# A change to a kernel

A Trainium2 kernel in raw Bass. Each change is traced through the code before it is run; then its result is given, and at the end why.

## The kernel

This version passes the check below. Parts that the changes do not touch are left out, as marked.

~~~python
from contextlib import ExitStack
import concourse.bass as bass
from concourse import mybir
F32 = mybir.dt.float32
F32R = mybir.dt.float32r
BF16 = mybir.dt.bfloat16
I32 = mybir.dt.int32
ALU = mybir.AluOpType
ACT = mybir.ActivationFunctionType
AX = mybir.AxisListType
ds = bass.ds
P = 128
BANK = 512
LN_EPS = 1e-5
LOWEST = -3.0e38
def moe_gnn_kernel(nc, x, adj, wgcn1, bgcn1, wgcn12, bgcn12, wg0, bg0, w1_0, b1_0, w2_0, b2_0, gamma, beta,
                   wgnn, wg1, w1_1, b1_1, w2_1, b2_1, out):
    N, D = x.shape
    KD = D // P
    NT = N // P
    WIDE = 512
    NB = N // WIDE
    UB = WIDE // P
    H = w1_0.shape[2]
    HC = H // P
# ... lines 26 to 32 left out
    W1, B1, W2, B2 = [w1_0, w1_1], [b1_0, b1_1], [w2_0, w2_1], [b2_0, b2_1]
    HB = H // BANK
    HCB = HC // HB
    adjT_d = nc.dram_tensor("adjT_d", [N, N], F32, kind="Internal").ap()
    xn_d = nc.dram_tensor("xn_d", [N, D], F32, kind="Internal").ap()
    y_d = [nc.dram_tensor(f"y{l}_d", [2 * N, D], F32, kind="Internal").ap() for l in range(2)]
    ctx = ExitStack()
    with ctx:
        base = ((nc.sbuf_base + 63) // 64) * 64
        top = [base]
        def sb(name, shape, dt, at=None):
            size = 1
            for s in shape[1:]:
                size *= s
            size *= 2 if dt == BF16 else 4
            off = top[0] if at is None else at
            t = nc.alloc_sbuf_tensor_at(name, shape, dt, offset=off)
            end = (off + size + 63) // 64 * 64
            if at is None:
                top[0] = end
            return t, end
        def lasting(name, shape, dt):
            return sb(name, shape, dt)[0]
        R = lasting("R", [P, NT, D], F32)
        ident = lasting("ident", [P, P], F32)[:]
        before = lasting("before", [P, P], BF16)
# ... lines 59 to 65 left out
        half = lasting("half", [P, NT], F32)
# ... lines 67 to 69 left out
        dis = lasting("dis", [P, 2, NT], F32)
        deg = lasting("deg", [P, 2, NT], F32)
        stats = lasting("stats", [P, UB, 6], F32)
        mvb = lasting("mvb", [P, UB, 2], F32)
        mv = lasting("mv", [P, NT, 2], F32)
        vare = lasting("vare", [P, NT], F32)
        rstd = lasting("rstd", [P, NT], F32)
        L = lasting("L", [P, NT, EMAX], F32)
        gate = lasting("gate", [P, 2, NT], F32)
# ... lines 79 to 82 left out
        shared = top[0]
        cur = [shared]
        def in_set(name, shape, dt):
            t, cur[0] = sb(name, shape, dt, at=cur[0])
            return t
# ... lines 88 to 90 left out
        RING = [2, 2, 4]
# ... lines 92 to 98 left out
        STG = 4
# ... lines 100 to 102 left out
        cur[0] = gnn_end
# ... lines 104 to 107 left out
        cur[0] = gnn_end - 2 * KD * D * 4 - 2 * KD * WIDE * 4
# ... lines 109 to 113 left out
        cur[0] = shared
        raw1 = in_set("raw1", [P, KD, H], F32)
        raw2 = in_set("raw2", [P, HC, D], F32)
        XN = in_set("XN", [P, NT, D], F32)
        w1hi = in_set("w1hi", [P, 2, KD, H], F32R)
        w1lo = in_set("w1lo", [P, 2, KD, H], F32R)
        w2hi = in_set("w2hi", [P, 2, HC, D], F32R)
        w2lo = in_set("w2lo", [P, 2, HC, D], F32R)
# ... lines 122 to 124 left out
        cur[0] = shared + NT * N * 4
        b1_bc = in_set("b1_bc", [P, 4, H], F32)
        b2_bc = in_set("b2_bc", [P, 4, D], F32)
# ... lines 128 to 132 left out
        gb_bc = in_set("gb_bc", [P, 2, D], F32)
        assert cur[0] <= gnn_end
        cur[0] = shared + NT * N * 4
# ... lines 136 to 159 left out
        Arhs2 = in_set("Arhs2", [P, NT, 2, TMAX], BF16)
        F_sb = in_set("F_sb", [P, 2, TMAX], F32)
        sl = in_set("sl", [P, 4, TMAX], F32)
# ... lines 163 to 171 stand in the diff
        cur[0] = shared + (KD * H + HC * D) * 4 + NT * D * 4
        U_sb = in_set("U_sb", [P, 2, D], F32)
# ... lines 174 to 185 stand in the diff
                names[name] = ctx.enter_context(nc.semaphore(name))
            return names[name]
        class Chain:
            def __init__(self, eng, sem, start=0):
                self.eng, self.sem, self.start, self.n = eng, sem, start, 0
            def done(self, ins):
                ins.then_inc(self.sem, 1)
                self.n += 1
                self.eng.wait_ge(self.sem, self.start + self.n)
        def step_apart(eng):
            eng.sem_inc(S("apart_pool" if eng is nc.gpsimd or "Gp" in type(eng).__name__ else "apart_dve"), 1)
        def per_token(ap, n):
            return ap.unsqueeze(2).to_broadcast([P, ap.shape[1], n])
        adjT_tiles = adjT_d.rearrange("(j p) i -> p j i", p=P)
        x_tiles = x.rearrange("(t p) d -> p t d", p=P)
        xn_tiles = xn_d.rearrange("(t p) d -> p t d", p=P)
        out_tiles = out.rearrange("(t p) d -> p t d", p=P)
        y_tiles = [y.rearrange("(k t p) d -> p t k d", p=P, k=2) for y in y_d]
# ... lines 204 to 206 left out
        def _(sp):
# ... lines 208 to 210 left out
            bc = lambda row, n: row.rearrange("(a n) -> a n", a=1).to_broadcast([P, n])
# ... lines 212 to 226 left out
            sp.wait_ge(S("xlo1"), NB)
            sp.dma_start(R[:], x_tiles).then_inc(S("x_again"), 16)
            for l in range(2):
                sp.sem_inc(S(f"xn_out{l}"), 16)
            sp.wait_ge(S("xn_out_ready0"), 1)
            sp.dma_start(xn_tiles[:, 0:UB, :], xnb[:]).then_inc(S("xn_out0"), 16)
            with sp.Fori(1, NB) as ib:
                sp.wait_ge(S("xn_out_ready0"), ib + 1)
                sp.dma_start(xn_tiles[:, ds(ib * UB, UB), :], xnb[:]).then_inc(S("xn_out0"), 16)
            def expert_loads(l):
# ... lines 237 to 272 stand in the diff
            GPB = NT // SJ
            def stream(ib, q, s):
                sp.dma_start(strm[s][:], adjT_tiles[:, q * SG * SJ + s * SJ:q * SG * SJ + (s + 1) * SJ,
                                                    ds(ib * WIDE, WIDE)]).then_inc(S(f"strm_in{s}"), 16)
# ... lines 277 to 282 left out
            with sp.Fori(1, NB) as ib:
# ... lines 284 to 287 left out
                sp.wait_ge(S("xn_out_ready1"), ib)
                sp.dma_start(xn_tiles[:, ds((ib - 1) * UB, UB), :], xnb[:]).then_inc(S("xn_out1"), 16)
# ... lines 290 to 301 stand in the diff
            c.done(pool.memset(ident, 0.0))
            c.done(pool.affine_select(out=ident, in_=ident, compare_op=ALU.not_equal, fill=1.0, base=0,
                                      pattern=[[-1, P]], channel_multiplier=1))
            c.done(pool.memset(half[:], -0.5))
            pool.sem_inc(S("consts"), 1)
# ... lines 307 to 325 left out
            with pool.Fori(0, NT // STG) as i:
                pool.wait_ge(S("deg_ready"), i + 1)
                step_apart(pool)
                four = ds(i * STG, STG)
                for dst, src in ((dis[:, 0, four], deg[:, 0, four]), (dis[:, 1, four], deg[:, 1, four]),
                                 (rstd[:, four], vare[:, four])):
                    pool.tensor_tensor(dst, src, half[:, 0:STG], ALU.pow).then_inc(S("dis"), 1)
            def residual(p, l):
                def self_loop(ib, j):
# ... lines 335 to 338 left out
                    part = strm[s][:, j % SJ, (j % UB) * P:(j % UB + 1) * P]
                    pool.tensor_tensor(part, part, loops[:, ds(ib + (NB - 1 - j // UB), 1), :].rearrange("p a n -> p (a n)"),
                                       ALU.add).then_inc(S("looped"), 1)
                def add(ib, u):
                    tile = R[:, ds(UB * ib + u, 1), :].rearrange("p a d -> p (a d)")
                    pool.wait_ge(S(f"u_sb{p}"), UB * ib + u + 3)
                    if p == 1:
                        pool.wait_ge(S("const_in"), 16 * 5)
                    step_apart(pool)
                    pool.tensor_tensor(tile, tile, bgcn_bc[:, 1, :] if p == 1 else U_sb[:, u % 2, :],
                                       ALU.add).then_inc(S(f"res{p}"), 1)
                def sigma(ib):
                    pool.wait_ge(S(f"vare{l}"), ib + 1)
                    step_apart(pool)
                    pool.tensor_tensor(rstd[:, ds(UB * ib, UB)], vare[:, ds(UB * ib, UB)], half[:, 0:UB],
                                       ALU.pow).then_inc(S(f"rstd{l}"), 1)
                def block_end(ib):
                    for u in range(UB):
                        add(ib, u)
                    sigma(ib)
                if p == 1:
# ... lines 360 to 371 stand in the diff
                        self_loop(ib, j)
                        if 6 <= j < 6 + UB:
                            add(ib - 1, j - 6)
                        if j == 12:
                            sigma(ib - 1)
                block_end(NB - 1)
            def expert_moves(l):
                E, T = EXPERTS[l], TILES[l]
                def gather(t):
# ... lines 381 to 383 left out
                    pool.indirect_dma_start(xg[:], None, xn_d, bass.IndirectOffsetOnAxis(idx_use[:, 0:1], 0),
                                            bounds_check=N - 1, oob_is_err=True).then_inc(S(f"xg_in{l}"), 16)
# ... lines 386 to 398 left out
                def split2_dyn(e, q):
                    slot = ds((e + 1) % 2, 1)
                    pool.wait_ge(S(f"w2_hi{l}"), 2 * (e + 1) + q + 1)
                    step_apart(pool)
                    pool.tensor_tensor(w2lo[:, slot, 4 * q:4 * q + 4, :].rearrange("p a c d -> p (a c) d"),
                                       raw2[:, 4 * q:4 * q + 4, :],
                                       w2hi[:, slot, 4 * q:4 * q + 4, :].rearrange("p a c d -> p (a c) d").bitcast(F32),
                                       ALU.subtract).then_inc(S(f"w2_split{l}"), 1)
                def tile(t, second=False):
                    if second:
                        next_gather(t)
                        split2_dyn(0, 0)
                        scatter(t - 1, first=True)
# ... lines 412 to 417 left out
                        split2_dyn(e, 0)
                    scatter(t - 1)
# ... lines 420 to 425 stand in the diff
                pool.wait_ge(S(f"xg_in{l}"), 16)
                pool.wait_ge(S(f"xt_done{l}"), 1)
# ... lines 428 to 430 left out
                with pool.Fori(2, SURE[l]) as t:
                    tile(t)
                with pool.Fori(SURE[l], T) as t:
# ... lines 434 to 439 left out
                pool.wait_ge(S(f"y_out{l}"), 16 * (t + 1))
                pool.wait_ge(S(f"xg_in{l}"), 16 * (t + 3))
# ... lines 442 to 451 stand in the diff
        def _(act):
            with act.Fori(0, NT) as r:
                for q in range(4):
                    act.wait_ge(S("at_psum"), 4 * r + q + 1)
                    act.activation(AT[:, 4 * q:4 * q + 4, ds(r * P, P)],
                                   PS[:, 4 + q, :].rearrange("p (j i) -> p j i", j=4), ACT.Copy).then_inc(S("at_copied"), 1)
            def split_x(p, src, q):
# ... lines 459 to 466 stand in the diff
                act.wait_ge(S("wg_in"), 16 * (p + 1))
                act.activation(Whi[:], Wraw[:], ACT.Copy).then_inc(S("whi"), 1)
            def gnn(p, mid_before=None):
                src_x = XN if p == 2 else R
                def steps(ib, mid=None):
                    for j in range(NT):
                        if p == 2:
                            act.wait_ge(S("looped"), NT * ib + j + 1)
                        if p == 1 and mid is first_mid and j < RING[0]:
                            act.wait_ge(S("a_free0"), NT * NB + j + 1)
                        act.wait_ge(S(f"a_free{p}"), NT * ib + j + 1)
                        src = strm[(j // SJ) % SG][:, j % SJ, :] if p == 2 else \
                            AT[:, j, ds(ib * WIDE, WIDE)]
                        act.activation(Ahis[p][:, j % RING[p], :], src, ACT.Copy).then_inc(S(f"ahi{p}"), 1)
                        if mid is not None:
                            mid(j)
                def split_g(ib, d):
# ... lines 484 to 488 left out
                    act.activation(Ghi[:, d, :], PS[:, ds((ib % 2) * KD + d, 1), :].rearrange("p a n -> p (a n)"),
                                   ACT.Copy).then_inc(S(f"ghi{p}"), 1)
                def relu(ib, u):
                    act.wait_ge(S(f"u_sb{p}"), UB * ib + u + 3)
                    tile = R[:, ds(UB * ib + u, 1), :].rearrange("p a d -> p (a d)")
                    act.activation(tile, tile, ACT.Relu,
                                   scale=dis[:, 0, ds(UB * ib + u, 1)]).then_inc(S(f"res{p}"), 1)
                def gate_in(l, ib, h):
                    act.wait_ge(S(f"xt_psum{l}"), 2 * ib + h + 1)
                    act.activation(xnT[:, h, :], PS[:, XT_PS[h], :], ACT.Copy).then_inc(S(f"xnT{l}"), 1)
# ... lines 499 to 506 left out
                                gate_in(p - 1, ib, h)
                    return mid
# ... lines 509 to 516 stand in the diff
                steps(0, first_mid)
# ... lines 518 to 538 stand in the diff
                    act.wait_ge(S(f"xt_done{l}"), t + 1)
                    act.activation(xThi[:], PS[:, XG_PS, 0:KD * P].rearrange("p (k t) -> p k t", k=KD),
                                   ACT.Copy).then_inc(S(f"x_hi{l}"), 1)
                def tile(t, first=False):
                    if first:
# ... lines 544 to 552 left out
                    if first:
# ... lines 554 to 557 left out
                    for b in range(HB):
                        act.wait_ge(S(f"ht_done{l}"), HB * t + b + 1)
                        act.activation(hThi[:, b * HCB:(b + 1) * HCB, :],
                                       PS[:, HT_PS[b], :].rearrange("p (c t) -> p c t", c=HCB),
                                       ACT.Copy).then_inc(S(f"h_hi{l}"), 1)
                    if first:
# ... lines 564 to 567 left out
                    else:
                        with act.If(opens == 1):
                            for k in range(1, KD):
                                split1_dyn(e, k)
                            act.wait_ge(S(f"y_done{l}"), t)
# ... lines 573 to 583 stand in the diff
                    tile(t)
                with act.Fori(SURE[l], T) as t:
                    used = act.value_load(table[0:1, 2, ds(t, 1)], min_val=0, max_val=1)
                    with act.If(used == 1):
                        tile(t)
                    act.nop()
# ... lines 590 to 602 stand in the diff
            experts(1, ACT.Gelu)
        @block.vector
        def _(dve):
            def norm_stats(src, u, sem, start):
                ch = Chain(dve, sem, start)
                step_apart(dve)
                ch.done(dve.bn_stats(stats[:, u, :], src))
                step_apart(dve)
                ch.done(dve.bn_aggr(mvb[:, u, :], stats[:, u, :]))
            dve.wait_ge(S("x_in"), 16)
            with dve.Fori(0, NT // STG) as i:
                turn = (2 * STG + 3) * i
                for u in range(STG):
                    T = i * STG + u
                    norm_stats(R[:, ds(T, 1), :].rearrange("p a d -> p (a d)"), u, S("stat0"), turn + 2 * u)
                    dve.wait_ge(S(f"stage_in{u}"), 16 * (i + 1))
                    dve.tensor_reduce(deg[:, 0, ds(T, 1)], stage[u][:], AX.X, ALU.add).then_inc(S(f"stage_read{u}"), 1)
                four = ds(i * STG, STG)
# ... lines 621 to 628 left out
                for u in range(STG):
                    T = i * STG + u
                    tile = R[:, ds(T, 1), :].rearrange("p a d -> p (a d)")
                    ins = dve.tensor_scalar(tile, tile, mvb[:, u, 0:1], rstd[:, ds(T, 1)], ALU.subtract, ALU.mult)
                ins.then_inc(S("x_scaled0"), 1)
            dve.wait_ge(S("x_scaled0"), NB)
            def split_x(p, src, q):
                dve.wait_ge(S(f"xhi{p}"), q + 1)
                dve.tensor_tensor(Xlo[:, UB * q:UB * q + UB, :], src[:, UB * q:UB * q + UB, :],
                                  Xhi[:, UB * q:UB * q + UB, :].bitcast(F32), ALU.subtract).then_inc(S(f"xlo{p}"), 1)
# ... lines 639 to 641 left out
            def gnn(p, mid_before=None):
                l = p - 1
                src_x = XN if p == 2 else R
                def steps(ib, mid=None):
                    for j in range(NT):
                        dve.wait_ge(S(f"ahi{p}"), NT * ib + j + 1)
                        src = strm[(j // SJ) % SG][:, j % SJ, :] if p == 2 else \
# ... lines 649 to 657 left out
                def project(ib, u):
# ... lines 659 to 662 left out
                    if p < 2:
# ... lines 664 to 666 left out
                        ins = dve.scalar_tensor_tensor(tile, up, dis[:, 0, ds(T, 1)], tile if p else bgcn_bc[:, 0, :],
                                                       ALU.mult, ALU.add)
                    else:
                        ins = dve.tensor_scalar(U_sb[:, u % 2, :], up, dis[:, 1, ds(T, 1)], 0.0, ALU.mult, ALU.max)
# ... lines 671 to 678 left out
                def normalise(ib, h):
                    if h == 0:
                        dve.wait_ge(S(f"rstd{l}"), ib + 1)
                    for u in (2 * h, 2 * h + 1):
                        ins = dve.tensor_scalar(xnb[:, u, :], R[:, ds(UB * ib + u, 1), :].rearrange("p a d -> p (a d)"),
                                                mvb[:, u, 0:1], rstd[:, ds(UB * ib + u, 1)],
                                                ALU.subtract, ALU.mult)
                    if h == 1:
                        ins.then_inc(S(f"xn_out_ready{l}"), 1)
# ... lines 688 to 700 left out
                            normalise(ib, j - 12)
                    return mid
# ... lines 703 to 710 stand in the diff
                steps(0, first_mid)
                with dve.Fori(1, NB) as ib:
                    steps(ib, after(ib - 1))
                return after(NB - 1)
            def router(l):
                E, T = EXPERTS[l], COLS[l]
                c = Chain(dve, S(f"route{l}"))
# ... lines 718 to 720 left out
                first_of = dec[:, EMAX - E:EMAX].unsqueeze(1).to_broadcast([P, NT, E])
                dve.wait_ge(S(f"lg_psum{l}"), NB)
                logits = PS[:, LG_PS, 0:NT * E].rearrange("p (t e) -> p t e", t=NT)
                op(dve.tensor_tensor(Lg, logits, bg_bc[:, 0:E].unsqueeze(1).to_broadcast([P, NT, E]), ALU.add)
# ... lines 725 to 757 left out
                for k, (B, A) in enumerate(((Brow, Arhs), (Brow2, Arhs2))):
# ... lines 759 to 763 left out
                    ins = dve.tensor_scalar(A[:, :, 1, 0:T], Acol[:, :, 0:T], pid[:, 0:1], None, ALU.mult)
# ... lines 765 to 780 left out
                op(dve.tensor_tensor(gate[:, 1, :], e2[:], zrec[:], ALU.mult))
                if l == 1:
                    op(dve.tensor_tensor(gsum[:], gate[:, 0, :], gate[:, 1, :], ALU.add))
                    op(dve.tensor_scalar(gsum[:], gsum[:], 1e-6, None, ALU.add))
                    op(dve.reciprocal(zrec[:], gsum[:]))
                    op(dve.tensor_tensor(gate[:], gate[:], zrec[:].unsqueeze(1).to_broadcast([P, 2, NT]), ALU.mult))
                dve.wait_ge(S(f"inv_out{l}"), 1)
                op(dve.tensor_copy(F_sb[:, :, 0:T], PS[:, SLOT_PS, 0:2 * T].rearrange("p (a t) -> p a t", a=2)))
                op(dve.scalar_tensor_tensor(sl[:, 0, 0:T], F_sb[:, 0, 0:T], float(P), F_sb[:, 1, 0:T], ALU.mult, ALU.add))
                op(dve.tensor_scalar(sl[:, 1, 0:T], F_sb[:, 0, 0:T], 0.0, 4.0 * N, ALU.is_equal, ALU.mult))
                op(dve.scalar_tensor_tensor(idx[:, 1, 0:T], sl[:, 0, 0:T], float(-P), sl[:, 1, 0:T], ALU.add, ALU.add))
                op(dve.tensor_scalar(sl[:, 2, 0:T], F_sb[:, 0, 0:T], NT + 0.5, -float(N), ALU.is_gt, ALU.mult))
                op(dve.scalar_tensor_tensor(sl[:, 3, 0:T], sl[:, 0, 0:T], float(-P), sl[:, 2, 0:T], ALU.add, ALU.add))
                op(dve.tensor_scalar(idx[:, 0, 0:T], sl[:, 3, 0:T], 0.0, None, ALU.max))
# ... lines 795 to 803 stand in the diff
                                      w1hi[:, ds((e + 1) % 2, 1), k, :].rearrange("p a h -> p (a h)").bitcast(F32),
                                      ALU.subtract).then_inc(S(f"w1_split{l}"), 1)
                def x_lo(t):
                    dve.wait_ge(S(f"x_hi{l}"), t + 1)
                    dve.tensor_tensor(xTlo[:], PS[:, XG_PS, 0:KD * P].rearrange("p (k t) -> p k t", k=KD),
                                      xThi[:].bitcast(F32), ALU.subtract).then_inc(S(f"x_lo{l}"), 1)
                def add_b2(t, slot, first=False):
                    dve.wait_ge(S(f"y_done{l}"), t + 1)
                    if not first:
                        dve.wait_ge(S(f"y_out{l}"), 16 * t)
                    dve.tensor_tensor(y_sb[:], PS[:, Y_PS, 0:D], b2_bc[:, ds(slot, 1), :].rearrange("p a d -> p (a d)"),
                                      ALU.add).then_inc(S(f"y_ready{l}"), 1)
                def tile(t, first=False, second=False):
                    if first:
                        e = 0
                    else:
                        e = dve.value_load(table[0:1, 0, ds(t, 1)], min_val=0, max_val=E - 1)
                        e_before = dve.value_load(table[0:1, 0, ds(t - 1, 1)], min_val=0, max_val=E - 1)
# ... lines 822 to 827 stand in the diff
                    x_lo(t + 1)
                    if first:
                        split1_dyn(0, 0)
                    else:
                        with dve.If(opens == 1):
                            split1_dyn(e, 0)
                        add_b2(t - 1, e_before % 4, first=second)
                    for b in range(HB):
                        dve.wait_ge(S(f"h_hi{l}"), HB * t + b + 1)
                        dve.tensor_tensor(hTlo[:, b * HCB:(b + 1) * HCB, :],
                                          PS[:, HT_PS[b], :].rearrange("p (c t) -> p c t", c=HCB),
                                          hThi[:, b * HCB:(b + 1) * HCB, :].bitcast(F32),
                                          ALU.subtract).then_inc(S(f"h_lo{l}"), 1)
                    if first:
                        for k in range(1, KD):
                            split1_dyn(0, k)
                    else:
                        with dve.If(opens == 1):
# ... lines 846 to 858 stand in the diff
                with dve.Fori(2, SURE[l]) as t:
                    tile(t)
                with dve.Fori(SURE[l], T) as t:
                    used = dve.value_load(table[0:1, 2, ds(t, 1)], min_val=0, max_val=1)
                    with dve.If(used == 1):
                        tile(t)
# ... lines 865 to 925 stand in the diff
            experts(1)
            combine1()
        @block.tensor
        def _(pe):
            pe.wait_ge(S("consts"), 1)
            for p in range(3):
                pe.sem_inc(S(f"a_free{p}"), RING[p])
                pe.sem_inc(S(f"u_done{p}"), 1)
                pe.sem_inc(S(f"u_sb{p}"), 2)
                pe.sem_inc(S(f"res{p}"), 2)
            def transposes(i, u, first):
                pe.wait_ge(S(f"stage_in{u}"), 16 * (i + 1))
                r = i * STG + u
                for q in range(4):
                    if not first:
                        pe.wait_ge(S("at_copied"), 4 * r + q - 3)
                    for k in range(4):
                        j = 4 * q + k
                        ins = pe.transpose(PS[:, 4 + q, k * P:(k + 1) * P], stage[u][:, j * P:(j + 1) * P], ident)
                    ins.then_inc(S("at_psum"), 1)
# ... lines 946 to 951 left out
            def gnn(p, mid_before=None):
                l = p - 1
                def steps(ib, mid=None):
                    for j in range(NT):
                        if mid is first_mid and j % UB == 0:
                            pe.wait_ge(S(f"xlo{p}"), j // UB + 1)
                        hi, lo = Ahis[p][:, j % RING[p], :], Alos[p][:, j % RING[p], :]
# ... lines 959 to 965 left out
                        for d in range(KD):
                            ins = pe.matmul(g[d], Xhi[:, j, dd[d]], lo, start=False, stop=(j == NT - 1))
# ... lines 968 to 970 left out
                def project(ib, u):
# ... lines 972 to 977 left out
                    for d in range(KD):
                        pe.matmul(up, Ghi[:, d, tt], Whi[:, d, :], start=(d == 0), stop=False)
                        pe.matmul(up, Ghi[:, d, tt], Wlo[:, d, :], start=False, stop=False)
                        ins = pe.matmul(up, Glo[:, d, tt], Whi[:, d, :], start=False, stop=(d == KD - 1))
                    ins.then_inc(S(f"u_done{p}"), 1)
                def gate_x(ib):
                    pe.wait_ge(S(f"xn_out_ready{l}"), ib + 1)
                    for h in range(2):
                        for n in range(2):
                            for k in range(KD):
                                at = (n * KD + k) * P
                                ins = pe.transpose(PS[:, XT_PS[h], at:at + P], xnb[:, 2 * h + n, k * P:(k + 1) * P], ident)
                        ins.then_inc(S(f"xt_psum{l}"), 1)
                def gate_y(ib):
                    E = EXPERTS[l]
                    pe.wait_ge(S(f"xnT{l}"), 2 * ib + 2)
                    for u in range(UB):
                        for k in range(KD):
                            at = ((u % 2) * KD + k) * P
                            ins = pe.matmul(PS[:, LG_PS, ds((ib * UB + u) * E, E)], xnT[:, u // 2, at:at + P], wgate[:, k, l, 0:E],
# ... lines 998 to 1017 left out
            def router(l):
                E, T = EXPERTS[l], COLS[l]
# ... lines 1020 to 1023 left out
                for k, (B, A) in enumerate(((Brow, Arhs), (Brow2, Arhs2))):
                    pe.wait_ge(S(f"inv_in{l}"), k + 1)
                    for t in range(NT):
                        ins = pe.matmul(PS[:, SLOT_PS, 0:2 * T].rearrange("p (a t) -> p a t", a=2), B[:, t, :],
                                        A[:, t, :, 0:T], start=(k == 0 and t == 0), stop=(k == 1 and t == NT - 1))
                ins.then_inc(S(f"inv_out{l}"), 1)
            def experts(l):
                E, T = EXPERTS[l], TILES[l]
                def up(t, slot):
                    for b in range(HB):
                        cols = slice(b * BANK, (b + 1) * BANK)
                        for k in range(KD):
                            hi = w1hi[:, ds(slot, 1), k, cols].rearrange("p a h -> p (a h)")
# ... lines 1037 to 1123 left out
~~~

## The check

Each version is built for the chip and then run in the instruction-level simulator with its race detector on. The run must end, and the outputs must be finite and agree with the reference within bounds. A version can fail by a data race, a semaphore race, a deadlock, NaN or inf, wrong values, a read of memory that it has not written, or a refusal by the build. The simulator fills memory that was never written with NaN and refuses most reads of bytes that still belong to an earlier tile. The race detector takes semaphore waits and drains, with what follows from them, as order. Queue order serves between TensorE's matmuls and transposes, except in the row-tile case below; on another engine it does not order a compute instruction's write after an earlier compute instruction's read, whatever the distance. It also counts as data races, when nothing orders them, two engines on one PSUM bank and 32-partition quadrant, reads included; two matmuls from different row tiles of one tiling mode into one bank and quadrant; and two Pool instructions in which different Q7 cores both read or both write the same 16 partitions, the cores being counted from each operand's start partition. A wait on an engine's compute instruction covers its earlier compute instructions. Most reads of SBUF or PSUM bytes last written under another tensor's name are refused, padding included.

## Change 1, to the kernel above

~~~diff
--- before.py
+++ after.py
@@ -163,9 +163,6 @@
         tcmp = in_set("tcmp", [1, TMAX, EMAX], F32)
         tsum = in_set("tsum", [1, 3, TMAX], F32)
         assert cur[0] <= nc.sbuf_usable_end
-        comb_off = shared + NT * N * 4 + 2 * NT * D * 4
-        Yc, _ = sb("Yc", [P, UB, 2, D], F32, at=comb_off)
-        assert comb_off + UB * 2 * D * 4 <= shared + NT * N * 4 + 2 * NT * D * 4 + 2 * 2 * WIDE * 4
         SG, SJ = 4, 2
         strm = [sb(f"strm{s}", [P, SJ, WIDE], F32, at=shared + s * SJ * WIDE * 4)[0] for s in range(SG)]
         assert SG * SJ * WIDE * 4 <= (KD * H + HC * D) * 4
@@ -174,12 +171,17 @@
         Ahi2 = in_set("Ahi2", [P, RING[2], WIDE], F32R)
         Alo2 = in_set("Alo2", [P, RING[2], WIDE], F32R)
         Ahis, Alos = [Ahi, Ahi, Ahi2], [Alo, Alo, Alo2]
+        Yc = in_set("Yc", [P, NB, 2, UB, D], F32)
+        cscale = in_set("cscale", [P, NT], F32)
+        cshift = in_set("cshift", [P, NT], F32)
+        assert cur[0] <= shared + NT * N * 4
         loops = in_set("loops", [P, 2 * NB - 1, P], F32)
         PS = ctx.enter_context(nc.psum_tensor("PS", [P, 8, BANK], F32))
         U_PS, XT_PS, LG_PS = (4, 5), (6, 4), 7
         H_PS, HT_PS, XG_PS, Y_PS = (0, 1), (2, 3), 4, 5
         RANK_PS, TOT_PS, SLOT_PS = 4, 5, 6
-        SPLIT_AT, SPLIT_AT_DVE = (0, 3, 10), (0, 3, 11)
+        SPLIT_AT = [(0, 3, 10)] * 2 + [(3, 7, 11)]
+        SPLIT_AT_DVE = [(0, 3, 11)] * 2 + [(3, 7, 11)]
         names = {}
         def S(name):
             if name not in names:
@@ -237,36 +239,37 @@
                 E = EXPERTS[l]
                 w1v = W1[l].rearrange("e (k p) h -> p e k h", p=P)
                 w2v = W2[l].rearrange("e (c p) d -> p e c d", p=P)
-                def load(e, slot, first=False):
-                    if not first:
-                        sp.wait_ge(S(f"w1_split{l}"), KD * e)
+                def load(e, slot):
+                    sp.wait_ge(S(f"w1_split{l}"), KD * e)
                     sp.dma_start(raw1[:], w1v[:, ds(e, 1), :, :].rearrange("p a k h -> p (a k) h")).then_inc(S(f"w1_in{l}"), 16)
                     sp.dma_start(b1_bc[:, slot, :], B1[l][ds(e, 1), :].to_broadcast([P, H])).then_inc(S(f"w1_in{l}"), 16)
-                    if not first:
-                        sp.wait_ge(S(f"w2_split{l}"), 2 * e)
+                    sp.wait_ge(S(f"w2_split{l}"), 2 * e)
                     sp.dma_start(raw2[:], w2v[:, ds(e, 1), :, :].rearrange("p a c d -> p (a c) d")).then_inc(S(f"w2_in{l}"), 16)
                     sp.dma_start(b2_bc[:, slot, :], B2[l][ds(e, 1), :].to_broadcast([P, D])).then_inc(S(f"w2_in{l}"), 16)
-                for e in range(4):
-                    load(e, e, first=e == 0)
+                sp.dma_start(raw1[:], w1v[:, 0, :, :]).then_inc(S(f"w1_in{l}"), 16)
+                sp.dma_start(raw2[:], w2v[:, 0, :, :]).then_inc(S(f"w2_in{l}"), 16)
+                sp.wait_ge(S(f"routed{l}"), 1)
+                if l == 0:
+                    sp.dma_start(gb_bc[:, 0, :], bc(gamma, D)).then_inc(S("gb_in"), 16)
+                    sp.dma_start(gb_bc[:, 1, :], bc(beta, D)).then_inc(S("gb_in"), 16)
+                sp.dma_start(b1_bc[:, 0, :], B1[l][0:1, :].to_broadcast([P, H])).then_inc(S(f"b_in{l}"), 16)
+                sp.dma_start(b2_bc[:, 0, :], B2[l][0:1, :].to_broadcast([P, D])).then_inc(S(f"b_in{l}"), 16)
+                for e in range(1, 4):
+                    load(e, e)
+                    if e == 1 and l == 0:
+                        sp.dma_start(XN[:], xn_tiles).then_inc(S("xn_in"), 16)
                 with sp.Fori(1, E // 4) as q:
                     for s in range(4):
                         load(q * 4 + s, s)
             sp.wait_ge(S("a_free1"), NT * NB + RING[1])
             sp.wait_ge(S("at_out"), 16)
             sp.wait_ge(S("xn_out0"), 16 * (NB + 1))
-            sp.dma_start(XN[:], xn_tiles).then_inc(S("xn_in"), 16)
-            sp.wait_ge(S("routed0"), 1)
-            sp.dma_start(gb_bc[:, 0, :], bc(gamma, D)).then_inc(S("xn_in"), 16)
-            sp.dma_start(gb_bc[:, 1, :], bc(beta, D)).then_inc(S("xn_in"), 16)
             expert_loads(0)
             def combine_loads(l):
                 sp.wait_ge(S(f"y_all{l}"), 1)
-                for k in range(2):
-                    sp.dma_start(Yc[:, :, k, :], y_tiles[l][:, 0:UB, k, :]).then_inc(S(f"yc_in{l}"), 16)
-                with sp.Fori(1, NB) as ib:
-                    sp.wait_ge(S(f"yc_read{l}"), ib)
+                for q in range(NB):
                     for k in range(2):
-                        sp.dma_start(Yc[:, :, k, :], y_tiles[l][:, ds(ib * UB, UB), k, :]).then_inc(S(f"yc_in{l}"), 16)
+                        sp.dma_start(Yc[:, q, k, :, :], y_tiles[l][:, q * UB:(q + 1) * UB, k, :]).then_inc(S(f"yc_in{l}"), 16)
             combine_loads(0)
             sp.wait_ge(S("wg_split"), 2)
             sp.dma_start(Wraw[:], Wg[2].rearrange("(k p) d -> p k d", p=P)).then_inc(S("wg_in"), 16)
@@ -290,12 +293,12 @@
             sp.wait_ge(S("xn_out_ready1"), NB)
             sp.dma_start(xn_tiles[:, (NB - 1) * UB:, :], xnb[:]).then_inc(S("xn_out1"), 16)
             sp.wait_ge(S("a_free2"), NT * NB + RING[2])
-            sp.wait_ge(S("routed1"), 1)
             expert_loads(1)
             combine_loads(1)
-            sp.wait_ge(S("final"), NB)
-            sp.dma_start(out_tiles, R[:]).then_inc(S("out_done"), 16)
-            sp.wait_ge(S("out_done"), 16)
+            for q in range(NB):
+                sp.wait_ge(S("final"), q + 1)
+                sp.dma_start(out_tiles[:, q * UB:(q + 1) * UB, :], R[:, q * UB:(q + 1) * UB, :]).then_inc(S("out_done"), 16)
+            sp.wait_ge(S("out_done"), 16 * NB)
         @block.gpsimd
         def _(pool):
             c = Chain(pool, S("pool_const"))
@@ -360,12 +363,33 @@
                     with pool.Fori(0, NB) as ib:
                         block_end(ib)
                     return
-                pool.wait_ge(S("cmb_vare"), 2)
                 pool.memset(loops[:], 0.0).then_inc(S("loops"), 1)
                 pool.wait_ge(S("loops"), 1)
                 pool.tensor_copy(loops[:, NB - 1, :], ident).then_inc(S("loops"), 1)
                 pool.wait_ge(S("loops"), 2)
+                def weighted_sum(q):
+                    pool.wait_ge(S("y_weighted"), q + 1)
+                    pool.tensor_tensor(Yc[:, q, 0, :, :], Yc[:, q, 0, :, :], Yc[:, q, 1, :, :],
+                                       ALU.add).then_inc(S("y_sum"), 1)
+                def comb_sigma(n, q):
+                    pool.wait_ge(S("cmb_vare"), n)
+                    four = slice(q * UB, (q + 1) * UB)
+                    pool.tensor_tensor(rstd[:, four], vare[:, four], half[:, 0:UB], ALU.pow).then_inc(S("cmb_rstd"), 1)
+                weighted_sum(0)
+                weighted_sum(1)
+                comb_sigma(1, 0)
+                weighted_sum(2)
+                comb_sigma(2, 1)
+                comb_sigma(3, 0)
+                weighted_sum(3)
+                comb_sigma(4, 2)
+                comb_sigma(5, 1)
                 for j in range(NT):
+                    if j == 2:
+                        comb_sigma(6, 3)
+                        comb_sigma(7, 2)
+                    if j == 6:
+                        comb_sigma(8, 3)
                     self_loop(0, j)
                 with pool.Fori(1, NB) as ib:
                     for j in range(NT):
@@ -420,6 +444,15 @@
                     with pool.If(opens == 1):
                         split2_dyn(e, 1)
                     pool.nop()
+                for k in range(KD):
+                    pool.wait_ge(S(f"w1_hi{l}"), k + 1)
+                    pool.tensor_tensor(w1lo[:, 0, k, :], raw1[:, k, :], w1hi[:, 0, k, :].bitcast(F32),
+                                       ALU.subtract).then_inc(S(f"w1_split{l}"), 1)
+                for q in range(2):
+                    four = slice(4 * q, 4 * q + 4)
+                    pool.wait_ge(S(f"w2_hi{l}"), q + 1)
+                    pool.tensor_tensor(w2lo[:, 0, four, :], raw2[:, four, :], w2hi[:, 0, four, :].bitcast(F32),
+                                       ALU.subtract).then_inc(S(f"w2_split{l}"), 1)
                 pool.wait_ge(S(f"routed{l}"), 1)
                 pool.wait_ge(S(f"xn_out{l}"), 16 * (NB + 1))
                 gather(0)
@@ -442,10 +475,6 @@
                 pool.sem_inc(S(f"y_all{l}"), 1)
             residual(1, 0)
             expert_moves(0)
-            pool.wait_ge(S("cmb_vare"), 1)
-            pool.tensor_tensor(rstd[:], vare[:], half[:], ALU.pow).then_inc(S("cmb_rstd"), 1)
-            pool.wait_ge(S("cmb_vare"), 2)
-            pool.tensor_tensor(rstd[:], vare[:], half[:], ALU.pow).then_inc(S("cmb_rstd"), 1)
             residual(2, 1)
             expert_moves(1)
         @block.scalar
@@ -459,8 +488,16 @@
                 if p == 1:
                     act.wait_ge(S("res0"), UB * (q + 1) + 2)
                     act.wait_ge(S("a_free0"), NT * NB + RING[0])
+                elif p == 0:
+                    act.wait_ge(S("x_scaled0"), NB)
                 else:
-                    act.wait_ge(S(f"x_scaled{p}"), NB if p == 0 else q + 1)
+                    act.wait_ge(S("x_shift"), q + 1)
+                    for u in range(UB):
+                        T = q * UB + u
+                        ins = act.activation(src[:, T, :], R[:, T, :], ACT.Identity, bias=cshift[:, T:T + 1],
+                                             scale=cscale[:, T:T + 1])
+                    ins.then_inc(S("x_scaled2"), 1)
+                    act.wait_ge(S("x_scaled2"), q + 1)
                 act.activation(Xhi[:, UB * q:UB * q + UB, :], src[:, UB * q:UB * q + UB, :],
                                ACT.Copy).then_inc(S(f"xhi{p}"), 1)
             def split_w(p):
@@ -509,8 +546,8 @@
                 def first_mid(j):
                     if mid_before is not None:
                         mid_before(j)
-                    if j in SPLIT_AT:
-                        split_x(p, src_x, 1 + SPLIT_AT.index(j))
+                    if j in SPLIT_AT[p]:
+                        split_x(p, src_x, 1 + SPLIT_AT[p].index(j))
                     if j == NT - 3:
                         split_w(p)
                 split_x(p, src_x, 0)
@@ -518,21 +555,30 @@
                 with act.Fori(1, NB) as ib:
                     steps(ib, after(ib - 1))
                 return after(NB - 1)
+            def combine0():
+                for q in range(NB):
+                    act.wait_ge(S("yc_in0"), 32 * (q + 1))
+                    for k in range(2):
+                        for u in range(UB):
+                            part = Yc[:, q, k, u, :]
+                            ins = act.activation(part, part, ACT.Copy, scale=gate[:, k, q * UB + u:q * UB + u + 1])
+                    ins.then_inc(S("y_weighted"), 1)
+            def first_expert(l):
+                act.wait_ge(S(f"w1_in{l}"), 16)
+                for k in range(KD):
+                    act.activation(w1hi[:, 0, k, :], raw1[:, k, :], ACT.Copy).then_inc(S(f"w1_hi{l}"), 1)
+                act.wait_ge(S(f"w2_in{l}"), 16)
+                for q in range(2):
+                    act.activation(w2hi[:, 0, 4 * q:4 * q + 4, :], raw2[:, 4 * q:4 * q + 4, :],
+                                   ACT.Copy).then_inc(S(f"w2_hi{l}"), 1)
             def experts(l, func):
                 E, T = EXPERTS[l], TILES[l]
-                def split1(e, k, slot):
-                    act.wait_ge(S(f"w1_in{l}"), 32 * (e + 1))
-                    act.activation(w1hi[:, slot, k, :], raw1[:, k, :], ACT.Copy).then_inc(S(f"w1_hi{l}"), 1)
-                def split2(e, q, slot):
-                    act.wait_ge(S(f"w2_in{l}"), 32 * (e + 1))
-                    act.activation(w2hi[:, slot, 4 * q:4 * q + 4, :], raw2[:, 4 * q:4 * q + 4, :],
-                                   ACT.Copy).then_inc(S(f"w2_hi{l}"), 1)
                 def split1_dyn(e, k):
-                    act.wait_ge(S(f"w1_in{l}"), 32 * (e + 2))
+                    act.wait_ge(S(f"w1_in{l}"), 32 * (e + 1) + 16)
                     act.activation(w1hi[:, ds((e + 1) % 2, 1), k, :].rearrange("p a h -> p (a h)"), raw1[:, k, :],
                                    ACT.Copy).then_inc(S(f"w1_hi{l}"), 1)
                 def split2_dyn(e, q):
-                    act.wait_ge(S(f"w2_in{l}"), 32 * (e + 2))
+                    act.wait_ge(S(f"w2_in{l}"), 32 * (e + 1) + 16)
                     act.activation(w2hi[:, ds((e + 1) % 2, 1), 4 * q:4 * q + 4, :].rearrange("p a c d -> p (a c) d"),
                                    raw2[:, 4 * q:4 * q + 4, :], ACT.Copy).then_inc(S(f"w2_hi{l}"), 1)
                 def x_hi(t):
@@ -573,11 +619,6 @@
                             for q in range(2):
                                 split2_dyn(e, q)
                         act.nop()
-                act.wait_ge(S(f"routed{l}"), 1)
-                for k in range(KD):
-                    split1(0, k, 0)
-                for q in range(2):
-                    split2(0, q, 0)
                 x_hi(0)
                 tile(0, first=True)
                 with act.Fori(1, SURE[l]) as t:
@@ -590,13 +631,17 @@
             end = gnn(1, gnn(0))
             for j in range(NT):
                 end(j)
+            first_expert(0)
             act.wait_ge(S("exp_in0"), 1)
             act.activation(ex[:, :, 0:EXPERTS[0]], rt[:, :, 0:EXPERTS[0]], ACT.Exp).then_inc(S("exp_out0"), 1)
             act.activation(e2[:], pick[:], ACT.Exp).then_inc(S("exp_out0"), 1)
             experts(0, ACT.Relu)
+            combine0()
             end = gnn(2)
             for j in range(NT):
                 end(j)
+            act.wait_ge(S("res2"), NT + 2)
+            first_expert(1)
             act.wait_ge(S("exp_in1"), 1)
             act.activation(ex[:, :, 0:EXPERTS[1]], rt[:, :, 0:EXPERTS[1]], ACT.Exp).then_inc(S("exp_out1"), 1)
             act.activation(e2[:], pick[:], ACT.Exp).then_inc(S("exp_out1"), 1)
@@ -703,8 +748,8 @@
                 def first_mid(j):
                     if mid_before is not None:
                         mid_before(j)
-                    if j in SPLIT_AT_DVE:
-                        split_x(p, src_x, 1 + SPLIT_AT_DVE.index(j))
+                    if j in SPLIT_AT_DVE[p]:
+                        split_x(p, src_x, 1 + SPLIT_AT_DVE[p].index(j))
                     if j == NT - 2:
                         split_w(p)
                 split_x(p, src_x, 0)
@@ -795,9 +840,6 @@
                 dve.sem_inc(S(f"routed{l}"), 1)
             def experts(l):
                 E, T = EXPERTS[l], TILES[l]
-                def split1(e, k, slot):
-                    hi = w1hi[:, slot, k, :]
-                    dve.tensor_tensor(w1lo[:, slot, k, :], raw1[:, k, :], hi.bitcast(F32), ALU.subtract).then_inc(S(f"w1_split{l}"), 1)
                 def split1_dyn(e, k):
                     dve.wait_ge(S(f"w1_hi{l}"), KD * (e + 1) + k + 1)
                     dve.tensor_tensor(w1lo[:, ds((e + 1) % 2, 1), k, :].rearrange("p a h -> p (a h)"), raw1[:, k, :],
@@ -822,6 +864,8 @@
                         opens = dve.value_load(table[0:1, 1, ds(t, 1)], min_val=0, max_val=1)
                     for b in range(HB):
                         dve.wait_ge(S(f"h_done{l}"), HB * t + b + 1)
+                        if first and b == 0:
+                            dve.wait_ge(S(f"b_in{l}"), 32)
                         bias = b1_bc[:, ds(e % 4, 1), b * BANK:(b + 1) * BANK].rearrange("p a h -> p (a h)")
                         dve.tensor_tensor(hrow[:, b * BANK:(b + 1) * BANK], PS[:, H_PS[b], :], bias,
                                           ALU.add).then_inc(S(f"h_biased{l}"), 1)
@@ -846,13 +890,10 @@
                             for k in range(1, KD):
                                 split1_dyn(e, k)
                         dve.nop()
-                for k in range(KD):
-                    dve.wait_ge(S(f"w1_hi{l}"), k + 1)
-                    split1(0, k, 0)
-                for q in range(2):
-                    dve.wait_ge(S(f"w2_hi{l}"), q + 1)
-                    dve.tensor_tensor(w2lo[:, 0, 4 * q:4 * q + 4, :], raw2[:, 4 * q:4 * q + 4, :],
-                                      w2hi[:, 0, 4 * q:4 * q + 4, :].bitcast(F32), ALU.subtract).then_inc(S(f"w2_split{l}"), 1)
+                if l == 0:
+                    dve.wait_ge(S("gb_in"), 32)
+                    dve.tensor_tensor(R[:], R[:], gb_bc[:, 1, :].unsqueeze(1).to_broadcast([P, NT, D]),
+                                      ALU.add).then_inc(S("r_beta"), 1)
                 x_lo(0)
                 tile(0, first=True)
                 tile(1, second=True)
@@ -865,61 +906,78 @@
                     dve.nop()
                 t = dve.value_load(last[0:1, l:l + 1], min_val=SURE[l] - 1, max_val=T - 1)
                 add_b2(t, (E - 1) % 4)
+            cc = Chain(dve, S("cmb0"))
+            def block_stats(src, q):
+                tiles = range(q * UB, (q + 1) * UB)
+                for u, T in enumerate(tiles):
+                    ins = dve.bn_stats(stats[:, u, :], src[:, T, :])
+                cc.done(ins)
+                for u, T in enumerate(tiles):
+                    ins = dve.bn_aggr(mv[:, T, :], stats[:, u, :])
+                cc.done(ins)
+                four = slice(q * UB, (q + 1) * UB)
+                dve.tensor_scalar(vare[:, four], mv[:, four, 1], LN_EPS, None, ALU.add).then_inc(S("cmb_vare"), 1)
+            def comb_a(q):
+                four = slice(q * UB, (q + 1) * UB)
+                dve.wait_ge(S("y_sum"), q + 1)
+                cc.done(dve.tensor_tensor(XN[:, four, :], XN[:, four, :], Yc[:, q, 0, :, :], ALU.add))
+                block_stats(XN, q)
+            def comb_b(q, n):
+                dve.wait_ge(S("cmb_rstd"), n)
+                tiles = range(q * UB, (q + 1) * UB)
+                for T in tiles:
+                    ins = dve.scalar_tensor_tensor(XN[:, T, :], XN[:, T, :], mv[:, T, 0:1], gb_bc[:, 0, :],
+                                                   ALU.subtract, ALU.mult)
+                cc.done(ins)
+                for T in tiles:
+                    ins = dve.scalar_tensor_tensor(R[:, T, :], XN[:, T, :], rstd[:, T:T + 1], R[:, T, :],
+                                                   ALU.mult, ALU.add)
+                cc.done(ins)
+                block_stats(R, q)
+            def comb_c(q, n):
+                dve.wait_ge(S("cmb_rstd"), n)
+                four = slice(q * UB, (q + 1) * UB)
+                cc.done(dve.tensor_tensor(cscale[:, four], rstd[:, four], dis[:, 1, four], ALU.mult))
+                dve.scalar_tensor_tensor(cshift[:, four], mv[:, four, 0], -1.0, cscale[:, four],
+                                         ALU.mult, ALU.mult).then_inc(S("x_shift"), 1)
             def combine0():
-                c = Chain(dve, S("cmb0"))
-                dve.wait_ge(S("xn_in"), 48)
-                for q in range(NB):
-                    dve.wait_ge(S("yc_in0"), 32 * (q + 1))
-                    for u in range(UB):
-                        T = q * UB + u
-                        c.done(dve.scalar_tensor_tensor(XN[:, T, :], Yc[:, u, 0, :], gate[:, 0, T:T + 1], XN[:, T, :], ALU.mult, ALU.add))
-                        c.done(dve.scalar_tensor_tensor(XN[:, T, :], Yc[:, u, 1, :], gate[:, 1, T:T + 1], XN[:, T, :], ALU.mult, ALU.add))
-                        c.done(dve.bn_stats(stats[:, u, :], XN[:, T, :]))
-                        c.done(dve.bn_aggr(mv[:, T, :], stats[:, u, :]))
-                    dve.sem_inc(S("yc_read0"), 1)
-                c.done(dve.tensor_scalar(vare[:], mv[:, :, 1], LN_EPS, None, ALU.add))
-                dve.sem_inc(S("cmb_vare"), 1)
-                dve.wait_ge(S("cmb_rstd"), 1)
-                for q in range(NB):
-                    sl4 = slice(q * UB, (q + 1) * UB)
-                    for u in range(UB):
-                        T = q * UB + u
-                        c.done(dve.tensor_scalar(XN[:, T, :], XN[:, T, :], mv[:, T, 0:1], rstd[:, T:T + 1], ALU.subtract, ALU.mult))
-                    bc4 = lambda n: gb_bc[:, n, :].unsqueeze(1).to_broadcast([P, UB, D])
-                    c.done(dve.tensor_tensor(XN[:, sl4, :], XN[:, sl4, :], bc4(0), ALU.mult))
-                    c.done(dve.tensor_tensor(XN[:, sl4, :], XN[:, sl4, :], bc4(1), ALU.add))
-                    c.done(dve.tensor_tensor(R[:, sl4, :], XN[:, sl4, :], R[:, sl4, :], ALU.add))
-                    for u in range(UB):
-                        T = q * UB + u
-                        c.done(dve.bn_stats(stats[:, u, :], R[:, T, :]))
-                        c.done(dve.bn_aggr(mv[:, T, :], stats[:, u, :]))
-                c.done(dve.tensor_scalar(vare[:], mv[:, :, 1], LN_EPS, None, ALU.add))
-                dve.sem_inc(S("cmb_vare"), 1)
-                dve.wait_ge(S("cmb_rstd"), 2)
-                c.done(dve.tensor_tensor(rstd[:], rstd[:], dis[:, 1, :], ALU.mult))
-                for q in range(NB):
-                    for u in range(UB):
-                        T = q * UB + u
-                        c.done(dve.tensor_scalar(XN[:, T, :], R[:, T, :], mv[:, T, 0:1], rstd[:, T:T + 1], ALU.subtract, ALU.mult))
-                    dve.sem_inc(S("x_scaled2"), 1)
+                dve.wait_ge(S("xn_in"), 16)
+                dve.wait_ge(S("r_beta"), 1)
+                comb_a(0)
+                comb_a(1)
+                comb_b(0, 1)
+                comb_a(2)
+                comb_b(1, 2)
+                comb_c(0, 3)
+            def combine0_rest(j):
+                if j == 0:
+                    comb_a(3)
+                    comb_b(2, 4)
+                    comb_c(1, 5)
+                if j == 3:
+                    comb_b(3, 6)
+                    comb_c(2, 7)
+                if j == 8:
+                    comb_c(3, 8)
             def combine1():
                 c = Chain(dve, S("cmb1"))
                 for q in range(NB):
                     dve.wait_ge(S("yc_in1"), 32 * (q + 1))
-                    for u in range(UB):
-                        T = q * UB + u
-                        for k in range(2):
-                            c.done(dve.scalar_tensor_tensor(R[:, T, :], Yc[:, u, k, :], gate[:, k, T:T + 1], R[:, T, :], ALU.mult, ALU.add))
-                    dve.sem_inc(S("yc_read1"), 1)
-                    dve.sem_inc(S("final"), 1)
-            dve.wait_ge(S("const_in"), 16 * 5)
+                    for k in range(2):
+                        for u in range(UB):
+                            T = q * UB + u
+                            ins = dve.scalar_tensor_tensor(R[:, T, :], Yc[:, q, k, u, :], gate[:, k, T:T + 1], R[:, T, :],
+                                                           ALU.mult, ALU.add)
+                        if k == 0:
+                            c.done(ins)
+                    ins.then_inc(S("final"), 1)
             end = gnn(1, gnn(0))
             for j in range(NT):
                 end(j)
             router(0)
             experts(0)
             combine0()
-            end = gnn(2)
+            end = gnn(2, combine0_rest)
             for j in range(NT):
                 end(j)
             router(1)
~~~

### Trace

1. Hunks, in order.
 - Yc moves to `[P, NB, 2, UB, D]` after Alo2, with new cscale and cshift; SPLIT_AT becomes per pass.
 - SP expert loads: expert 0's raw1 and raw2 go before `routed`; new `b_in`, `gb_in`; XN load moves after load(1).
 - `combine_loads` becomes eight DMAs on `yc_in{l}`; `out` is stored per block.
 - Pool: y sums, sigmas and expert 0's lo splits; the `cmb_vare` wait before loops goes.
 - ACT: XN scaling, `combine0` weighting, `first_expert`.
 - DVE: expert 0 splits go, beta is added to R, combine0 is split into comb_a/b/c, combine1 is regrouped, and the `const_in` wait before gnn goes.

2. Sizes. raw2 is used in two groups of four, so HC=8 and H=1024. Two KD*P groups for XT fill a bank, so KD=2 and D=256. Sixteen source tiles give NT=16, N=2048, NB=4, UB=4. From shared: raw1 ends at 8192, raw2 16384, XN 32768, w1hi 49152, w1lo 65536, w2hi 81920, w2lo 98304. U_sb is 32768–34816, Ahi2 ends at 43008, Alo2 51200, Yc 83968, cscale and cshift 84096, loops 87680. The assert limit is 131072, so space closes with wide room.

3. Does Yc overwrite live weights? It covers parts of w1lo, w2hi and w2lo. SP issues it after `y_all{l}`, which Pool raises after `pool.wait_ge(S(f"y_out{l}"), 16 * (t + 1))`. The last y depends on `y_done`, hence on PE's last matmul. The loops memset follows the same wait in Pool's stream, so losing the `cmb_vare` wait does no harm.

4. Early raw loads. For l=0 they overwrite AT, after SP waits `a_free1`, `at_out` and `xn_out0`. For l=1 they overwrite strm (16384 bytes exactly) after the full `a_free2`. ACT's w1hi write over U_sb and Ahi2 follows `act.wait_ge(S("res2"), NT + 2)`. Both are ordered.

5. Weight counts. `w1_in` gets 16 for expert 0, then 32 per expert: expert 1 needs 48, and `32 * (e + 1) + 16` with e=0 gives 48. load(1) waits `w1_split` >= 2, which Pool's two subtractions give. DVE's next increment needs expert 1's raw data, so the two producers of `w1_split` are ordered. The first bias read has `b_in` >= 32, the total of its two DMAs.

6. Sigma counts. DVE's `cmb_vare` order by block is 0,1,0,2,1,3,2,3. Pool's calls are (1,0),(2,1),(3,0),(4,2),(5,1),(6,3),(7,2),(8,3): a match. DVE j=0 needs rstd 4 and 5, issued before Pool's self_loop(0). DVE j=3 needs 6 and 7, issued at Pool j=2 after vare values from DVE j=0. DVE j=8 needs 8, issued at Pool j=6 after DVE j=3. ACT needs `x_shift` 2 at j=3 (DVE j=0), 3 at j=7 (DVE j=3), 4 at j=11 (DVE j=8). PE j=4 needs `xlo2` 2, from DVE j=3. No cycle appears.

7. Is gb_bc clobbered by gnn(2) while comb_b still reads it? It lies past b1_bc and b2_bc, at or above 131072+20480=151552. If Xhi and Xlo follow AT, Xlo block 0 ends at 151552, and DVE writes block 1 only at j=3, after `mid_before(j)` ran comb_b(3,6) with its `cc.done`. The full layout is left out, but this order avoids that overlap.

8. Values. R takes beta early; comb_b then adds (XN-mean)*gamma*rstd. ACT's scale is rstd*dis and its bias is -mean*cscale, the same affine result. stats, mv, vare and rstd reuse is separated by `cc.done` and the `cmb_rstd` waits.

9. Does anything still cover the constants? The removed `dve.wait_ge(S("const_in"), 16 * 5)` stood before DVE's read of `bgcn_bc[:, 0, :]`. Pool has its own wait for p=1. The three lines after `if p < 2:` and those before it are left out, so another DVE wait may stand there. It remains a possible data race that the printed lines do not decide.

10. The Yc stream. SP now runs, for q=0..3 and k=0,1, `sp.dma_start(Yc[:, q, k, :, :], ...).then_inc(S(f"yc_in{l}"), 16)` with nothing between. The removed loop held `sp.wait_ge(S(f"yc_read{l}"), ib)`, so at most two DMAs were open and 32*(q+1) was always the total issued. Now eight are in flight, adding up to 128 on one semaphore.
 ACT runs `act.wait_ge(S("yc_in0"), 32 * (q + 1))`. At q=0 the value 32 can come from (0,0) and (1,0), or from partial engine increments of all eight, while (0,1) has not landed. At q=1, 64 likewise fits many sets; only q=3, 128, is unique.
 The Trainium skill's DMA page says completion is not FIFO per issuing engine, and warns of exactly this: two in-flight DMAs sharing one semaphore let a threshold pass before the earlier data has landed. DVE's `dve.wait_ge(S("yc_in1"), 32 * (q + 1))` has the same flaw. ACT's following `part` read and write of Yc then has no proven order after its DMA.

11. Other shared semaphores: `gb_in` is awaited at its total of 32. `out_done` is awaited only at 64, the total of four stores, each behind `final` >= q+1. `xn_in` has one DMA. These close.

12. Weighing. The sigma and split schedules and the aliasing hold. The fault present on every schedule is `yc_in`: a threshold that different DMA increments can meet, first at combine0 q=0. The lost `const_in` wait would be met earlier as a data race but rests on unseen lines. The forecast is a semaphore race on `yc_in0`.

Verdict before the run: it fails with a semaphore race (chance of passing: 14 in 100).

### Result

The version failed with a semaphore race.

~~~text
SemaphoreRace: Activation (I-2525) waits for semaphore $130 yc_in0 >= 32, which can be met by SP (I-393) (incremented it to 16), SP (I-394) (incremented it to 32) and also by SP (I-399) (incremented it to 112), SP (I-400) (incremented it to 128): on hardware the wait may pass after either.
~~~

## Trying a fix

Step 10 found this fault. For block 0's `yc_in0 >= 32`, I-393 and I-394 bring 16 and 32, I-399 and I-400 bring 112 and 128. Each block needs its own semaphore, as for `yc_in1`. Sharing those over both layers and merging `gb_in` into `b_in` keeps the number of semaphores unchanged.

~~~diff
--- before.py
+++ after.py
@@ -251,8 +251,8 @@
                 sp.wait_ge(S(f"routed{l}"), 1)
                 if l == 0:
-                    sp.dma_start(gb_bc[:, 0, :], bc(gamma, D)).then_inc(S("gb_in"), 16)
-                    sp.dma_start(gb_bc[:, 1, :], bc(beta, D)).then_inc(S("gb_in"), 16)
-                sp.dma_start(b1_bc[:, 0, :], B1[l][0:1, :].to_broadcast([P, H])).then_inc(S(f"b_in{l}"), 16)
-                sp.dma_start(b2_bc[:, 0, :], B2[l][0:1, :].to_broadcast([P, D])).then_inc(S(f"b_in{l}"), 16)
+                    sp.dma_start(gb_bc[:, 0, :], bc(gamma, D)).then_inc(S("b_in"), 16)
+                    sp.dma_start(gb_bc[:, 1, :], bc(beta, D)).then_inc(S("b_in"), 16)
+                sp.dma_start(b1_bc[:, 0, :], B1[l][0:1, :].to_broadcast([P, H])).then_inc(S("b_in"), 16)
+                sp.dma_start(b2_bc[:, 0, :], B2[l][0:1, :].to_broadcast([P, D])).then_inc(S("b_in"), 16)
                 for e in range(1, 4):
                     load(e, e)
@@ -270,5 +270,5 @@
                 for q in range(NB):
                     for k in range(2):
-                        sp.dma_start(Yc[:, q, k, :, :], y_tiles[l][:, q * UB:(q + 1) * UB, k, :]).then_inc(S(f"yc_in{l}"), 16)
+                        sp.dma_start(Yc[:, q, k, :, :], y_tiles[l][:, q * UB:(q + 1) * UB, k, :]).then_inc(S(f"yc_blk{q}"), 16)
             combine_loads(0)
             sp.wait_ge(S("wg_split"), 2)
@@ -558,5 +558,5 @@
             def combine0():
                 for q in range(NB):
-                    act.wait_ge(S("yc_in0"), 32 * (q + 1))
+                    act.wait_ge(S(f"yc_blk{q}"), 32)
                     for k in range(2):
                         for u in range(UB):
@@ -866,5 +866,5 @@
                         dve.wait_ge(S(f"h_done{l}"), HB * t + b + 1)
                         if first and b == 0:
-                            dve.wait_ge(S(f"b_in{l}"), 32)
+                            dve.wait_ge(S("b_in"), 32 * (l + 2))
                         bias = b1_bc[:, ds(e % 4, 1), b * BANK:(b + 1) * BANK].rearrange("p a h -> p (a h)")
                         dve.tensor_tensor(hrow[:, b * BANK:(b + 1) * BANK], PS[:, H_PS[b], :], bias,
@@ -892,5 +892,5 @@
                         dve.nop()
                 if l == 0:
-                    dve.wait_ge(S("gb_in"), 32)
+                    dve.wait_ge(S("b_in"), 64)
                     dve.tensor_tensor(R[:], R[:], gb_bc[:, 1, :].unsqueeze(1).to_broadcast([P, NT, D]),
                                       ALU.add).then_inc(S("r_beta"), 1)
@@ -963,5 +963,5 @@
                 c = Chain(dve, S("cmb1"))
                 for q in range(NB):
-                    dve.wait_ge(S("yc_in1"), 32 * (q + 1))
+                    dve.wait_ge(S(f"yc_blk{q}"), 64)
                     for k in range(2):
                         for u in range(UB):
~~~

Each block's semaphore gets 32 in layer 0 and 32 more in layer 1, where all earlier waits have passed, so 32 and 64 are totals. `b_in` reaches 64 in layer 0 and 96 in layer 1, again totals. Five names replace five, so the semaphore budget is unchanged. The eight DMAs still run together. The risk left is a fault hidden later in combine0 or layer 1, or the `const_in` wait of step 9. Chance of passing: 72 in 100.

The patched version passed the check.

The patched version passed, so the reported race is gone; it was not run on a chip. The patch cures the fault: every wait on `yc_blk` and `b_in` now equals the total that can have been issued by then, and all eight DMAs of a layer may still be open. It gives up little: the beta add now also waits for the two bias loads. That the merge of `gb_in` into `b_in` is needed is not proven.

## Why change 1 failed

The rule is in the message and in the Trainium skill's DMA page: completion is not FIFO per issuing engine, and two DMAs in flight on one semaphore can pass a threshold before the earlier data has landed. Before the change, `sp.wait_ge(S(f"yc_read{l}"), ib)` kept only one block's two DMAs open. A chip could scale Yc bytes before their DMA writes them; harm is likely there, though not run.

The trace in hindsight. Step 10 decided it, and it holds: of the thresholds 32, 64, 96 and 128, only the last is unique. The flaw that it also names for `yc_in1` is not in the message; the patched version removes it.

Step 9's doubt about `const_in` rested on left-out lines. The patch does not touch it and the patched version passed, so it was no fault under the check. Step 7 guessed where Xhi and Xlo lie; the patched version keeps that layout and order, and the check reported no race there. Step 2's sizes were inferred from printed slices, the shape definitions being partly left out.

To carry over. When a change removes the wait that kept few DMAs in flight on one semaphore, compare each waited value with the total that can then have been issued. Where a value is below it, and the increments that it does not count are ordered neither after the wait nor after those that it counts, give each block its own semaphore, wait for the full total, or order the later DMAs behind the wait.
